# A change to a kernel

A Trainium2 kernel in raw Bass. Each change is traced through the code before it is run; then its result is given, and at the end why.

## The kernel

This version passes the check below. Parts that the changes do not touch are left out, as marked.

~~~python
from contextlib import ExitStack
import numpy as np
import concourse.bass as bass
from concourse import mybir
F32 = mybir.dt.float32
F32R = mybir.dt.float32r
U32 = mybir.dt.uint32
ALU = mybir.AluOpType
ACT = mybir.ActivationFunctionType
AX_X = mybir.AxisListType.X
P = 128
BANK = 512
H = 16
HD = 32
HP = P // HD
DCA = 16
# ... lines 17 to 21 left out
class Units:
    def __init__(self, banks, steps):
        self.place, self.slope, self.first = {}, {}, {}
        base = [0] * banks
        for step, names, first_b, times in steps:
            per = [len(range(k, len(names), banks)) for k in range(banks)]
            for n, name in enumerate(names):
                self.place[step, name] = (n % banks, base[n % banks] + n // banks)
            self.slope[step], self.first[step] = per, first_b
            base = [base[k] + per[k] * times for k in range(banks)]
    def bank(self, step, name):
        return self.place[step, name][0]
    def count(self, step, name, b):
        k, n = self.place[step, name]
        return (b - self.first[step]) * self.slope[step][k] + n
def wait(eng, sem, value):
    if not isinstance(value, int) or value > 0:
        eng.wait_ge(sem, value)
def bass_xattn_moe(nc, x, ctx, Wq, bq, Wk, bk, Wv, bv, Wdca, bdca, qn_w, qn_b, kn_w, kn_b,
                   kd_w, kd_b, Wo, bo, gate_W, W1, b1, W2, b2, out):
# ... lines 42 to 55 stand in the diff
    KEYS = ctx.shape[1] - DCA
    T = S // P
    KC = D // P
    CC = KD // P
    NC = 2
    CK = KEYS // NC
    G = H // HP
    HH = H // 2
    W = 2 * HD
# ... lines 65 to 70 stand in the diff
    ctx_main = ctx[:, 0:KEYS, :].rearrange("b (c p) d -> b p c d", p=CK)
    def sem(name):
# ... lines 73 to 81 stand in the diff
    bo_b = sb("bo_b", [P, D])
    affine = sb("affine", [P, 6])
    sel = sb("sel", [2 * H, 2, P], F32R)
    own = sb("own", [P, HP])
    mask = sb("mask", [P, 2, HH * HD])
# ... lines 87 to 107 stand in the diff
    mxa, den, ld, lt = (sb(n, [P, T, 2 * H]) for n in ("mxa", "den", "ld", "lt"))
    nm = sb("nm", [P, T, H])
    ed = sb("ed", [P, T, H, DCA])
# ... lines 111 to 113 left out
    kdT = sb("kdT", [P, G, B * DCA])
# ... lines 115 to 117 left out
    wdca = pt[0][:, :, :].rearrange("p a n -> p (a n)").rearrange("p (c n) -> p c n", c=CC)
    spare = pt[1][:, :, :].rearrange("p a n -> p (a n)")
    bd_b = spare[:, 0:2 * D]
# ... lines 121 to 134 stand in the diff
    ln_st, ln_ag, ln_rs, xh_rdy = sem("ln_st"), sem("ln_ag"), sem("ln_rs"), sem("xh_rdy")
    sq_rdy, var_rdy, rstd, norm = sem("sq_rdy"), sem("var_rdy"), sem("rstd"), sem("norm")
    split = sem("split")
    ctx_rdy = sem("ctx_rdy")
    res_rdy, kd_rdy, vbd_rdy = sem("res_rdy"), sem("kd_rdy"), sem("vbd_rdy")
    d_max, d_exp, d_den = sem("d_max"), sem("d_exp"), sem("d_den")
    g_max, ln_rdy, lt_rdy, sh_hi = sem("g_max"), sem("ln_rdy"), sem("lt_rdy"), sem("sh_hi")
    GEMM = ["Q0", "Q1", "KV00", "KV01", "KV10", "KV11"]
    BODY = ["SD", "WO0", "XT0", "XT1", "CT", "Q0", "Q1", "KV00", "KV01", "KV10", "KV11", "WO1",
            "LT", "QT0", "QT1", "SDT", "KT0", "KT1", "PV0", "PV1", "PV2", "PV3"]
# ... lines 145 to 152 stand in the diff
        ("tail", WOUT, B, 1)])
    DOES_ATTN, DOES_PROJ, DOES_WO = ("first", "body", "last"), ("pro", "first", "body"), (
        "body", "last", "tail")
    def begin(eng, step, name, b):
        wait(eng, evac[u.bank(step, name)], u.count(step, name, b))
        return ring[u.bank(step, name)]
    def taken(step, name):
        return evac[u.bank(step, name)]
    def wait_full(eng, step, name, b):
        eng.wait_ge(full[u.bank(step, name)], u.count(step, name, b) + 1)
        return ring[u.bank(step, name)]
    def wait_evac(eng, step, name, b):
        eng.wait_ge(evac[u.bank(step, name)], u.count(step, name, b) + 1)
    def walk(eng, body):
# ... lines 167 to 169 left out
            body("body", 2 * i + 1, 1)
            body("body", 2 * i + 2, 0)
        body("body", B - 3, 1)
# ... lines 173 to 182 stand in the diff
        half = kv1[par][0:CK, (k - T) // 2, (k - T) % 2, :, 0:HD]
        return half.rearrange("p (g h) d -> p g h d", h=HP)
    def packed_k(k):
        c, half = (k - T) // 2, (k - T) % 2
        return heads(kn[0:CK, c, half * HH * HD:(half + 1) * HH * HD])
    def squares(n, values):
        return sq[n % 2][0:values.shape[0], 0:values.shape[1] * P].rearrange(
            "p (g h d) -> p g h d", h=HP, d=HD)
    def squares_of_head(k, values):
        return vs[0:values.shape[0], k, 0:values.shape[1] * HP].rearrange("p (g h) -> p g h", h=HP)
# ... lines 193 to 216 stand in the diff
            rows = vd_dram[b].unsqueeze(0) if isinstance(b, int) else vd_dram[bass.ds(b, 1)]
            sp.dma_start(vrep[:, :], rows.broadcast_to([HH, DCA, D])).then_inc(vr_ld, 16)
        def stack_parts(b, par, n):
            tensor, hi, lo, order, done = ((QS, q_hi, q_lo, (0, 2, 1), q_in),
                                           (KS, k_hi, k_lo, (0, 1, 2), k_in))[n]
            sp.wait_ge(split, 4 * b + 2 * n + 2)
            dst = tensor[par][:, :, :, :].rearrange("p h g n -> p h (g n)")
            for part, blk in zip((hi, hi, lo), order):
                sp.dma_start(dst[blk * HD:(blk + 1) * HD, :, :].bitcast(F32),
# ... lines 226 to 240 stand in the diff
                    sp.dma_start(QS[par][row:row + 1, :, :, :].rearrange("p h g n -> p (h g) n").bitcast(F32),
                                 part[0:H, :].bitcast(F32)).then_inc(sh_in, 16)
            if step in DOES_WO:
                wait_evac(sp, step, "WO0", b)
                wait_evac(sp, step, "WO1", b)
                sp.dma_start(x2_dram[b - 1], xres[:, :, :]).then_inc(x2_st, 16)
            if step in DOES_PROJ:
                stack_parts(b + 1, 1 - par, 0)
            if step in DOES_WO:
# ... lines 250 to 257 stand in the diff
        sel32 = sq[0][0:2 * H, 0:2 * P]
        pool.memset(ident[:, :], 0.0).then_inc(const, 1)
        pool.memset(sel32, 0.0).then_inc(const, 1)
        pool.memset(mask[:, :, :], 1.0).then_inc(const, 1)
        pool.memset(neg_half[:, :], -0.5).then_inc(const, 1)
        pool.memset(eps_ln[:, :], EPS_LN).then_inc(const, 1)
        pool.memset(scratch[:, :], 0.0).then_inc(const, 1)
        pool.wait_ge(const, 6)
        pool.affine_select(out=ident[:, :], in_=ident[:, :], compare_op=ALU.not_equal, fill=1.0,
                           base=0, pattern=[[-1, P]], channel_multiplier=1).then_inc(const, 1)
        sel_v = sel32.rearrange("j (a h k) -> j (a h) k", a=2, h=HH)
        pool.affine_select(out=sel_v, in_=sel_v, compare_op=ALU.not_equal, fill=1.0, base=-H,
                           pattern=[[-1, H], [0, DCA]], channel_multiplier=1).then_inc(const, 1)
        for a in range(2):
            m = mask[:, a, :].rearrange("p (h d) -> p h d", h=HH)
            pool.affine_select(out=m, in_=m, compare_op=ALU.is_ge, fill=0.0, base=0,
                               pattern=[[-DCA, HH], [0, HD]], channel_multiplier=1).then_inc(const, 1)
        pool.wait_ge(const, 10)
        for a in range(2):
            m = mask[:, a, :].rearrange("p (h d) -> p h d", h=HH)
# ... lines 278 to 289 stand in the diff
                pool.tensor_tensor(rs[:, :], mv[:, :, 1], eps_ln[:, :], ALU.add).then_inc(ln_rs, 1)
                pool.wait_ge(ln_rs, 2 * (b + 1) + 1)
# ... lines 292 to 301 stand in the diff
            if step in DOES_PROJ:
                pool.wait_ge(vr_ld, 16 * (b + 2))
                if step in DOES_ATTN:
                    pool.wait_ge(full[u.bank(step, "PV3")], u.count(step, "PV3", b) + 1)
                pool.tensor_tensor(vbd[:, :], vrep[:, :], mask[:, :, :].rearrange("p a n -> p (a n)"),
                                   ALU.mult).then_inc(vbd_rdy, 1)
        walk(pool, body)
# ... lines 309 to 340 stand in the diff
                bank = begin(pe, step, f"XT{j}", b)
                for k in range(2):
                    for t in range(T):
                        last = pe.transpose(bank[:, (k * T + t) * P:(k * T + t + 1) * P],
                                            xh[:, t, (2 * j + k) * P:(2 * j + k + 1) * P], ident[:, :])
                last.then_inc(full[u.bank(step, f"XT{j}")], 1)
            pe.wait_ge(c_ld, 16 * (b + 2))
# ... lines 348 to 352 left out
            last.then_inc(full[u.bank(step, "CT")], 1)
        def project(step, b, k):
            name = GEMM[k]
            bank = begin(pe, step, name, b)
# ... lines 357 to 368 stand in the diff
                                     start=(cc == 0), stop=(cc == CC - 1))
# ... lines 370 to 376 stand in the diff
                                        q1[:, t, 2 * j + g, :, :].rearrange("p d h -> p (d h)"),
# ... lines 378 to 384 stand in the diff
                    for c in range(NC):
                        last = pe.transpose(bank[:, g * KEYS + c * CK:g * KEYS + (c + 1) * CK],
                                            kn[0:CK, c, (2 * j + g) * P:(2 * j + g + 1) * P],
                                            ident[0:CK, 0:CK])
                last.then_inc(full[u.bank(step, f"KT{j}")], 1)
        def dca_scores(step, b, par):
            bank = begin(pe, step, "SD", b)
            pe.wait_ge(split, 4 * b + 1)
# ... lines 393 to 440 left out
        def values(step, b, par, g):
# ... lines 442 to 463 left out
        def body(step, b, par):
            attn, proj, wout = step in DOES_ATTN, step in DOES_PROJ, step in DOES_WO
# ... lines 466 to 490 left out
                q_transposes(step, b, 0)
                q_transposes(step, b, 1)
            if attn:
# ... lines 494 to 501 stand in the diff
                for g in range(3):
                    values(step, b, par, g)
                    if g < 2:
# ... lines 505 to 509 left out
    def _(act):
        for c in range(ND):
            act.dma_start(ydca[:, c, :],
# ... lines 513 to 519 stand in the diff
                           ACT.Copy).then_inc(taken(step, name), 1)
        def square(step, b, name, n, values):
            wait_evac(act, step, name, b)
            wait(act, var_rdy, 2 * (n - 1))
            act.activation(squares(n, values), values, ACT.Square, scale=HD ** -0.5).then_inc(sq_rdy, 1)
        def affine_out(step, b, name, dst, cols, n):
            bank = wait_full(act, step, name, b)
# ... lines 527 to 539 stand in the diff
            for i in range(HP):
                h = i * G + quad
                s = sc[k % 2][:, i // 2, (i % 2) * KEYS:(i % 2 + 1) * KEYS]
# ... lines 543 to 545 left out
        def probabilities(step, b, p):
# ... lines 547 to 549 left out
                wait_full(act, step, f"PV{g - 2}", b)
            act.activation(pt[g % 2][0:CK, (p % 2) * 2:(p % 2) * 2 + 2, :], sc[p % 2][0:CK, :, :],
# ... lines 552 to 563 stand in the diff
            if proj:
                copy_out(step, b, "XT0", xT[:, 0:2, :], 2 * S)
                copy_out(step, b, "XT1", xT[:, 2:4, :], 2 * S)
# ... lines 567 to 588 left out
            if attn:
# ... lines 590 to 592 left out
                act.activation(ld[:, :, :], den[:, :, :], ACT.Ln).then_inc(ln_rdy, 1)
# ... lines 594 to 597 left out
            if attn:
                bank = wait_full(act, step, "SDT", b)
                act.activation(pdt[:, :, :], bank[:, :].rearrange("p (a n) -> p a n", a=2), ACT.Exp,
# ... lines 601 to 645 stand in the diff
            dve.wait_ge(rstd, n + 1)
# ... lines 647 to 665 stand in the diff
                dve.bn_stats(st6[:, t, :], xin[:, t, :]).then_inc(ln_st, 1)
            dve.wait_ge(ln_st, T * (b + 2))
# ... lines 668 to 684 left out
        def bias_out(step, b, k, par):
            bank = wait_full(dve, step, GEMM[k], b)
            if k < T:
                dst, bias, rows = q_values(k), by_head(bq_b[:, :]), P
            else:
                c, half = (k - T) // 2, (k - T) % 2
                dst = kv1[par][0:CK, c, half, :, :].rearrange("p h w -> p (h w)")
                bias, rows = bkv_b[0:CK, half * D:(half + 1) * D], CK
            made = by_head(bank[:, :]) if k < T else bank[0:rows, :]
# ... lines 694 to 702 left out
        def dca_keys(b):
            shape = [P, G, HP, DCA]
            dve.tensor_tensor(kdb[:, :, :].rearrange("p g (h k) -> p g h k", h=HP),
                              kdT[:, :, bass.ts(b, DCA)].unsqueeze(2).broadcast_to(shape),
                              own[:, :].unsqueeze(1).unsqueeze(3).broadcast_to(shape),
                              ALU.mult).then_inc(kd_rdy, 1)
        def ctx_out(step, b, g):
            bank = wait_full(dve, step, f"PV{g}", b)
            dve.tensor_copy(ot[:, g, :], bank[:, 0:S]).then_inc(taken(step, f"PV{g}"), 1)
        def residual(step, b, t):
            if t == 0:
                dve.wait_ge(res_rdy, b)
# ... lines 715 to 725 stand in the diff
                values = head_norm_values(k, 1 - par)
                normalise(k, n + k, values, values if k < T else packed_k(k))
            def var(k):
# ... lines 729 to 734 stand in the diff
                dve.tensor_reduce(mxa[:, :, H:2 * H], s, AX_X, ALU.max).then_inc(d_max, 1)
                dve.wait_ge(d_max, b + 1)
                dve.tensor_tensor(ed[:, :, :, :], s, mxa[:, :, H:2 * H].unsqueeze(3).broadcast_to(
# ... lines 738 to 743 stand in the diff
                group_max(b, 0)
                group_max(b, 1)
                dve.wait_ge(d_exp, b + 1)
                dve.tensor_reduce(den[:, :, H:2 * H], ed[:, :, :, :], AX_X, ALU.add).then_inc(d_den, 1)
# ... lines 748 to 784 left out
            if attn:
                bank = wait_full(dve, step, "LT", b)
                dve.tensor_copy(s_hi[:, :], bank[0:2 * H, 0:S]).then_inc(sh_hi, 1)
                dve.wait_ge(sh_hi, b + 1)
                dve.tensor_tensor(s_lo[:, :], bank[0:2 * H, 0:S], s_hi[:, :].bitcast(F32),
                                  ALU.subtract).then_inc(taken(step, "LT"), 1)
            if proj:
                var(5)
                for k in range(3, 6):
                    scale(k)
# ... lines 795 to 815 stand in the diff
    def sem(name):
        return stack.enter_context(nc.semaphore(name))
# ... lines 818 to 825 stand in the diff
    neg_half, eps_ln = sb("f_neg_half", [P, T]), sb("f_eps_ln", [P, T])
    ones = sb("f_ones", [P, 1])
# ... lines 828 to 831 left out
    xh = sb("f_xh", [P, T, D])
    xT = [sb(f"f_xT_{part}", [P, KC, S], F32R) for part in ("hi", "lo")]
# ... lines 834 to 841 left out
    hT = [sb(f"hT_{part}", [P, TOP, FC, S], F32R) for part in ("hi", "lo")]
    HI, LO = 0, 1
    PASSES = ((HI, HI), (HI, LO), (LO, HI))
    ring = [stack.enter_context(nc.psum_tensor(f"f_ring{i}", [P, BANK], F32)) for i in range(8)]
# ... lines 846 to 852 stand in the diff
    h_rdy, res = sem("h_rdy"), sem("res")
    x_hi, h_hi = sem("x_hi"), sem("h_hi")
    BODY = ["H0", "H1", "H2", "XS", "H3", "HT0", "GT", "XT0", "HT1", "HR", "XT1", "OUT0", "OUT1"]
# ... lines 856 to 859 left out
    def begin(eng, step, name, b):
        wait(eng, evac[u.bank(step, name)], u.count(step, name, b))
        return ring[u.bank(step, name)]
    def taken(step, name):
        return evac[u.bank(step, name)]
    def wait_full(eng, step, name, b):
        eng.wait_ge(full[u.bank(step, name)], u.count(step, name, b) + 1)
        return ring[u.bank(step, name)]
    def wait_evac(eng, step, name, b):
        eng.wait_ge(evac[u.bank(step, name)], u.count(step, name, b) + 1)
# ... lines 870 to 884 left out
    def _(sp):
        sp.dma_start(x2[0][:, :, :], x2_dram[0]).then_inc(x_ld[0], 16)
        for c in range(KC):
# ... lines 888 to 902 stand in the diff
                    sp.wait_ge(res, 2 * T * (b - 1) + T)
                sp.dma_start(x2[1 - par][:, :, :], x2_dram[b + 1]).then_inc(x_ld[1 - par], 16)
            if step in ("body", "last"):
                wait_evac(sp, "body", f"OUT{T - 1}", b - 1)
                sp.dma_start(out_t[b - 1], xo[:, :, :]).then_inc(o_st, 16)
            if step == "last":
                wait_evac(sp, step, f"OUT{T - 1}", b)
                sp.dma_start(out_t[B - 1], xo[:, :, :]).then_inc(o_st, 16)
# ... lines 911 to 913 left out
    def _(pool):
# ... lines 915 to 934 left out
    def _(pe):
# ... lines 936 to 1028 left out
                for t in range(T):
                    output(step, b, ex, t)
        walk(pe, body)
# ... lines 1032 to 1038 stand in the diff
            ffn, nxt = step in DOES_FFN, step in DOES_NEXT
            if ffn:
                for n in range(len(PAIRS)):
# ... lines 1042 to 1044 left out
                    if n == 3 and nxt:
                        bank = wait_full(act, step, "XS", b)
                        act.activation(xsum[:, :], bank[:, 0:KC], ACT.Copy).then_inc(taken(step, "XS"), 1)
# ... lines 1048 to 1068 left out
            if step == "pro":
                for n in range(NE):
                    high_parts(n)
        walk(act, body)
# ... lines 1073 to 1078 stand in the diff
                last = dve.tensor_tensor(whole, whole.bitcast(F32), hi.bitcast(F32), ALU.subtract)
            last.then_inc(w_lo, 1)
        def body(step, b, par, half):
# ... lines 1082 to 1108 left out
            if ffn:
# ... lines 1110 to 1122 left out
                for t in range(T):
                    bank = ring[u.bank(step, f"HT{t}")]
                    for e in range(TOP):
                        dve.wait_ge(h_hi, 6 * b + 2 * t + 2)
                        part = (slice(None), e, slice(0, FC - 1), slice(t * P, (t + 1) * P))
# ... lines 1128 to 1189 left out
    for i, (shape, dtype) in enumerate(_OUTS):
# ... lines 1191 to 1196 left out
~~~

## The check

Each version is built for the chip and then run in the instruction-level simulator with its race detector on. The run must end, and the outputs must be finite and agree with the reference within bounds. A version can fail by a data race, a semaphore race, a deadlock, NaN or inf, wrong values, a read of memory that it has not written, or a refusal by the build. The simulator fills memory that was never written with NaN and refuses most reads of bytes that still belong to an earlier tile.

## Change 1, to the kernel above

~~~diff
--- before.py
+++ after.py
@@ -42,14 +42,57 @@
     B, S, D = x.shape
     x2_dram = nc.dram_tensor("x2_scratch", (B, P, S // P, D), F32, kind="Internal").ap()
     vd_dram = nc.dram_tensor("vdca_scratch", (B, DCA, D), F32, kind="Internal").ap()
-    with ExitStack() as stack:
-        attention_phase(nc, stack, x, ctx, Wq, bq, Wk, bk, Wv, bv, Wdca, bdca, qn_w, qn_b, kn_w,
-                        kn_b, kd_w, kd_b, Wo, bo, x2_dram, vd_dram)
-    with ExitStack() as stack:
-        ffn_phase(nc, stack, x2_dram, gate_W, W1, b1, W2, b2, out)
+    with ExitStack() as outer:
+        with ExitStack() as stack:
+            early = early_buffers(nc, stack, x, ctx)
+        moe = MoeWeights(nc, outer, W1, W2)
+        with ExitStack() as stack:
+            attention_phase(nc, stack, early, moe, x, ctx, Wq, bq, Wk, bk, Wv, bv, Wdca, bdca, qn_w,
+                            qn_b, kn_w, kn_b, kd_w, kd_b, Wo, bo, x2_dram, vd_dram)
+        with ExitStack() as stack:
+            ffn_phase(nc, stack, moe, x2_dram, gate_W, W1, b1, W2, b2, out)
+def early_buffers(nc, stack, x, ctx):
+    _, S, D = x.shape
+    KD, KEYS = ctx.shape[2], ctx.shape[1] - DCA
+    T, KC, CC, G, NC = S // P, D // P, KD // P, H // HP, 2
+    buffers = {}
+    for name, shape, dt in (
+        ("wq", [P, KC, D], F32), ("wkv", [P, CC, 2 * D], F32),
+        ("xin", [P, T, D], F32), ("xh", [P, T, D], F32), ("xT", [P, KC, S], F32),
+        ("cin", [P, NC, KD], F32), ("cT", [P, CC, KEYS], F32),
+        ("q1", [P, T, G, HD, HP], F32),
+        ("kf", [P, G, KEYS], F32),
+        ("q_hi", [P, G, S], F32R), ("q_lo", [P, G, S], F32R),
+        ("k_hi", [P, G, KEYS], F32R), ("k_lo", [P, G, KEYS], F32R),
+        ("kv1_0", [P, NC, 2, H // 2, 2 * HD], F32), ("qf0", [P, G, S], F32),
+    ):
+        buffers[name] = stack.enter_context(nc.sbuf_tensor(name, shape, dt))
+    return buffers
+class MoeWeights:
+    def __init__(self, nc, stack, W1, W2):
+        self.NE, self.D, self.FF = W1.shape
+        self.W1, self.W2 = W1, W2
+        self.FC = -(-self.FF // P)
+        self.FR = self.FF - (self.FC - 1) * P
+        self.first = stack.enter_context(
+            nc.sbuf_tensor("w1_lo", [P, self.NE, self.D // P, self.FF], F32R))
+        self.second = stack.enter_context(
+            nc.sbuf_tensor("w2_lo", [P, self.NE, self.FC, self.D], F32R))
+        self.loaded = [stack.enter_context(nc.semaphore(f"moe_ld{n}")) for n in range(2 * self.NE)]
+    def load(self, eng, n):
+        e, FC, FR = n % self.NE, self.FC, self.FR
+        if n < self.NE:
+            eng.dma_start(self.first[:, e, :, :].bitcast(F32),
+                          self.W1[e].rearrange("(c p) f -> p c f", p=P)).then_inc(self.loaded[n], 16)
+            return
+        eng.dma_start(self.second[:, e, 0:FC - 1, :].bitcast(F32),
+                      self.W2[e, 0:(FC - 1) * P].rearrange("(c p) n -> p c n", p=P)
+                      ).then_inc(self.loaded[n], 16)
+        eng.dma_start(self.second[0:FR, e, FC - 1, :].bitcast(F32),
+                      self.W2[e, (FC - 1) * P:self.FF]).then_inc(self.loaded[n], 16)
 def carry_wait(dve, scratch):
     return dve.tensor_copy(scratch[:, 0:1], scratch[:, 1:2])
-def attention_phase(nc, stack, x, ctx, Wq, bq, Wk, bk, Wv, bv, Wdca, bdca, qn_w, qn_b, kn_w, kn_b,
+def attention_phase(nc, stack, early, moe, x, ctx, Wq, bq, Wk, bk, Wv, bv, Wdca, bdca, qn_w, qn_b, kn_w, kn_b,
                     kd_w, kd_b, Wo, bo, x2_dram, vd_dram):
     B, S, D = x.shape
     KD = ctx.shape[2]
@@ -65,6 +108,7 @@
     BLK = 3 * HD
     ST = BLK + 2
     STACKED = 3 * 16
+    EARLY_LOADS = 4
     ND = 2
     BD = B // ND
     x_t = x.rearrange("b (t p) d -> b p t d", p=P)
@@ -73,9 +117,9 @@
         return stack.enter_context(nc.semaphore(name))
     def sb(name, shape, dt=F32):
         return stack.enter_context(nc.sbuf_tensor(name, shape, dt))
+    wq, wkv, xin, xh, xT, cin, cT, q1, kf, q_hi, q_lo, k_hi, k_lo = (
+        early[n] for n in "wq wkv xin xh xT cin cT q1 kf q_hi q_lo k_hi k_lo".split())
     ident = sb("ident", [P, P])
-    wq = sb("wq", [P, KC, D])
-    wkv = sb("wkv", [P, CC, 2 * D])
     wo = sb("wo", [P, KC, D])
     bq_b = sb("bq_b", [P, D])
     bkv_b = sb("bkv_b", [P, 2 * D])
@@ -87,21 +131,12 @@
     neg_half = sb("neg_half", [P, H])
     eps_ln = sb("eps_ln", [P, T])
     scratch = sb("scratch", [P, 2])
-    xin = sb("xin", [P, T, D])
-    xh = sb("xh", [P, T, D])
-    xT = sb("xT", [P, KC, S])
     kn = xh
-    cin = sb("cin", [P, NC, KD])
-    cT = sb("cT", [P, CC, KEYS])
     xres = sb("xres", [P, T, D])
-    q1 = sb("q1", [P, T, G, HD, HP])
-    kv1 = [sb(f"kv1_{i}", [P, NC, 2, HH, W]) for i in range(2)]
+    kv1 = [early["kv1_0"], sb("kv1_1", [P, NC, 2, HH, W])]
     sq = [sb(f"sq{i}", [P, D]) for i in range(2)]
     vs = sb("vs", [P, 6, H])
-    qf = [sb(f"qf{i}", [P, G, S]) for i in range(2)]
-    kf = sb("kf", [P, G, KEYS])
-    q_hi, q_lo = sb("q_hi", [P, G, S], F32R), sb("q_lo", [P, G, S], F32R)
-    k_hi, k_lo = sb("k_hi", [P, G, KEYS], F32R), sb("k_lo", [P, G, KEYS], F32R)
+    qf = [early["qf0"], sb("qf1", [P, G, S])]
     QS = [sb(f"QS{i}", [ST, HP, G, S], F32R) for i in range(2)]
     KS = [sb(f"KS{i}", [ST, HP, G, KEYS], F32R) for i in range(2)]
     st6, mv, rs = sb("st6", [P, T, 6]), sb("mv", [P, T, 2]), sb("rs", [P, T])
@@ -121,14 +156,17 @@
     ydca = spare[:, 2 * D:2 * D + ND * KD].rearrange("p (c n) -> p c n", c=ND)
     ydT = spare[:, 3 * D:3 * D + CC * ND * P].rearrange("p (c n) -> p c n", c=CC)
     vdca = ot[:, :, :].rearrange("p a n -> p (a n)").rearrange("p (c n) -> p c n", c=ND)
-    wsum = vs[:, :, :].rearrange("p a n -> p (a n)")
+    dk = kv1[1][:, :, :, :, :].rearrange("p c a h w -> p (c a h w)")
+    wsum = den[:, :, :].rearrange("p t n -> p (t n)")
     ring = [stack.enter_context(nc.psum_tensor(f"ring{i}", [P, BANK], F32)) for i in range(4)]
     sc = [stack.enter_context(nc.psum_tensor(f"sc{i}", [P, 2, BANK], F32)) for i in range(2)]
     full = [sem(f"full{i}") for i in range(4)]
     evac = [sem(f"evac{i}") for i in range(4)]
     sc_full = [sem(f"sc_full{i}") for i in range(2)]
     sc_evac = [sem(f"sc_evac{i}") for i in range(2)]
-    w_ld, y_ld, x_ld, c_ld, r_ld, vr_ld = (sem(n) for n in "w_ld y_ld x_ld c_ld r_ld vr_ld".split())
+    wq_ld, wkv_ld, b_ld, wd_ld, wo_ld, af_ld = (
+        sem(n) for n in "wq_ld wkv_ld b_ld wd_ld wo_ld af_ld".split())
+    y_ld, x_ld, c_ld, r_ld, vr_ld = (sem(n) for n in "y_ld x_ld c_ld r_ld vr_ld".split())
     q_in, k_in, sh_in = sem("q_in"), sem("k_in"), sem("sh_in")
     x2_st, vd_st = sem("x2_st"), sem("vd_st")
     const, ones, prep = sem("const"), sem("ones"), sem("prep")
@@ -145,8 +183,8 @@
     ATTN = ["SD", "LT", "SDT", "PV0", "PV1", "PV2", "PV3"]
     WOUT = ["WO0", "WO1"]
     u = Units(4, [
-        ("dca", ["YT", "DK0", "DV0", "DK1", "DV1", "KD0", "KD1"], 0, 1),
-        ("pro", [n for n in BODY if n not in ATTN + WOUT], -1, 1),
+        ("pro", [n for n in BODY if n not in ATTN + WOUT + ["KT0", "KT1"]] + [
+            "YT", "DK0", "DV0", "DK1", "DV1", "KT0", "KT1", "KD0", "KD1"], -1, 1),
         ("first", [n for n in BODY if n not in WOUT], 0, 1),
         ("body", BODY, 1, B - 2),
         ("last", [n for n in BODY if n in ATTN + WOUT], B - 1, 1),
@@ -173,10 +211,14 @@
         body("body", B - 2, 0)
         body("last", B - 1, 1)
         body("tail", B, 0)
+    def norms(step, b):
+        return 0 if step == "pro" else ND + 6 * (b + 1)
     def heads(packed):
         return packed.rearrange("p (g d h) -> p g h d", d=HD, h=HP)
     def q_values(k):
         return q1[:, k, :, :, :].rearrange("p g d h -> p g h d")
+    def dca_values(c):
+        return heads(dk[:, c * D:(c + 1) * D])
     def head_norm_values(k, par):
         if k < T:
             return q_values(k)
@@ -193,24 +235,23 @@
     block = stack.enter_context(nc.Block())
     @block.sync
     def _(sp):
-        for dst, src in (
-            (wdca, Wdca.rearrange("(c p) n -> p c n", p=P)),
-            (bd_b, bdca.partition_broadcast(P)),
-            (wq[:, :, :], Wq.rearrange("(c p) n -> p c n", p=P)),
-            (wkv[:, :, 0:D], Wk.rearrange("(c p) n -> p c n", p=P)),
-            (wkv[:, :, D:2 * D], Wv.rearrange("(c p) n -> p c n", p=P)),
-            (bq_b[:, :], bq.partition_broadcast(P)),
-            (bkv_b[:, 0:D], bk.partition_broadcast(P)),
-            (bkv_b[:, D:2 * D], bv.partition_broadcast(P)),
-            (bo_b[:, :], bo.partition_broadcast(P)),
-            (wo[:, :, :], Wo.rearrange("(c p) n -> p c n", p=P)),
-        ):
-            sp.dma_start(dst, src).then_inc(w_ld, 16)
-        for c in range(ND):
-            wait_evac(sp, "dca", f"DV{c}", 0)
-            sp.dma_start(vd_dram[c * BD:(c + 1) * BD].rearrange("b k n -> (b k) n"),
-                         vdca[:, c, :]).then_inc(vd_st, 16)
-        sp.wait_ge(vd_st, 16 * ND)
+        sp.dma_start(xin[:, :, :], x_t[0]).then_inc(x_ld, 16)
+        sp.dma_start(wq[:, :, :], Wq.rearrange("(c p) n -> p c n", p=P)).then_inc(wq_ld, 16)
+        sp.dma_start(cin[0:CK, :, :], ctx_main[0]).then_inc(c_ld, 16)
+        sp.dma_start(wkv[:, :, 0:D], Wk.rearrange("(c p) n -> p c n", p=P)).then_inc(wkv_ld, 16)
+        sp.dma_start(wkv[:, :, D:2 * D], Wv.rearrange("(c p) n -> p c n", p=P)).then_inc(wkv_ld, 16)
+        for dst, src in ((bq_b[:, :], bq), (bkv_b[:, 0:D], bk), (bkv_b[:, D:2 * D], bv)):
+            sp.dma_start(dst, src.partition_broadcast(P)).then_inc(b_ld, 16)
+        sp.dma_start(wdca, Wdca.rearrange("(c p) n -> p c n", p=P)).then_inc(wd_ld, 16)
+        sp.dma_start(bd_b, bdca.partition_broadcast(P)).then_inc(wd_ld, 16)
+        sp.dma_start(wo[:, :, :], Wo.rearrange("(c p) n -> p c n", p=P)).then_inc(wo_ld, 16)
+        sp.dma_start(bo_b[:, :], bo.partition_broadcast(P)).then_inc(wo_ld, 16)
+        def store_vdca():
+            for c in range(ND):
+                wait_evac(sp, "pro", f"DV{c}", -1)
+                sp.dma_start(vd_dram[c * BD:(c + 1) * BD].rearrange("b k n -> (b k) n"),
+                             vdca[:, c, :]).then_inc(vd_st, 16)
+            sp.wait_ge(vd_st, 16 * ND)
         def load_vrep(b):
             if not isinstance(b, int) or b != 0:
                 sp.wait_ge(vbd_rdy, b)
@@ -226,15 +267,19 @@
                              part[:, :, :].rearrange("p g n -> p (g n)").bitcast(F32)).then_inc(done, 16)
         def body(step, b, par):
             if step in DOES_PROJ:
-                if step == "pro":
-                    sp.dma_start(xin[:, :, :], x_t[0]).then_inc(x_ld, 16)
-                    sp.dma_start(cin[0:CK, :, :], ctx_main[0]).then_inc(c_ld, 16)
                 if not (isinstance(b, int) and b + 2 >= B):
                     sp.wait_ge(xh_rdy, T * (b + 2))
                     sp.dma_start(xin[:, :, :], x_t[b + 2]).then_inc(x_ld, 16)
                     wait_full(sp, step, "CT", b)
                     sp.dma_start(cin[0:CK, :, :], ctx_main[b + 2]).then_inc(c_ld, 16)
-                load_vrep(b + 1)
+                if step != "pro":
+                    load_vrep(b + 1)
+            if step == "last":
+                sp.wait_ge(ctx_rdy, B - 1)
+                sp.wait_ge(q_in, STACKED * B)
+                sp.wait_ge(k_in, STACKED * B)
+                for n in range(EARLY_LOADS):
+                    moe.load(sp, n)
             if step in DOES_ATTN:
                 wait_evac(sp, step, "LT", b)
                 for row, part in ((BLK, s_hi), (BLK + 1, s_lo)):
@@ -250,8 +295,14 @@
                 sp.wait_ge(x2_st, 16 * b)
             if step in DOES_ATTN:
                 sp.dma_start(xres[:, :, :], x_t[b]).then_inc(r_ld, 16)
+            if step == "last":
+                for n in range(EARLY_LOADS, 2 * moe.NE):
+                    moe.load(sp, n)
             if step in DOES_PROJ:
                 stack_parts(b + 1, 1 - par, 1)
+            if step == "pro":
+                store_vdca()
+                load_vrep(0)
         walk(sp, body)
     @block.gpsimd
     def _(pool):
@@ -278,12 +329,15 @@
             pool.affine_select(out=m, in_=m, compare_op=ALU.is_ge, fill=0.0, base=DCA - 1,
                                pattern=[[DCA, HH], [0, HD]], channel_multiplier=-1).then_inc(const, 1)
         pool.tensor_copy(sel[:, :, :].rearrange("j a p -> j (a p)"), sel32).then_inc(const, 1)
+        for i in range(2):
+            wait(pool, ones, i)
+            pool.wait_ge(const, 13)
+            pool.memset(KS[i][BLK:ST, :, :, :].bitcast(F32), 1.0).then_inc(ones, 1)
+        pool.wait_ge(ones, 2)
         def root(k, n, rows, heads):
             w = vs[0:rows, k, 0:heads]
             pool.wait_ge(var_rdy, 2 * (n + 1))
             pool.tensor_tensor(w, w, neg_half[0:rows, 0:heads], ALU.pow).then_inc(rstd, 1)
-        for c in range(ND):
-            root(c, c, P, H)
         def body(step, b, par):
             if step in DOES_PROJ:
                 pool.wait_ge(ln_ag, T * (b + 2))
@@ -292,10 +346,13 @@
                 pool.tensor_tensor(rs[:, :], rs[:, :], neg_half[:, 0:T], ALU.pow).then_inc(ln_rs, 1)
             if step in DOES_PROJ:
                 for k in range(6):
-                    root(k, ND + 6 * (b + 1) + k, P if k < T else CK, H if k < T else HH)
+                    root(k, norms(step, b) + k, P if k < T else CK, H if k < T else HH)
+            if step == "pro":
+                for c in range(ND):
+                    root(c, 6 + c, P, H)
             if step in DOES_ATTN:
                 pool.wait_ge(r_ld, 16 * (b + 1))
-                pool.wait_ge(w_ld, 16 * 16)
+                pool.wait_ge(wo_ld, 32)
                 pool.tensor_tensor(xres[:, :, :], xres[:, :, :],
                                    bo_b[:, :].unsqueeze(1).broadcast_to([P, T, D]),
                                    ALU.add).then_inc(res_rdy, 1)
@@ -309,32 +366,34 @@
     @block.tensor
     def _(pe):
         pe.wait_ge(const, 13)
-        pe.wait_ge(y_ld, 16 * ND)
-        bank = begin(pe, "dca", "YT", 0)
-        for cc in range(CC):
+        def project_dca():
+            pe.wait_ge(y_ld, 16 * ND)
+            bank = begin(pe, "pro", "YT", -1)
+            for cc in range(CC):
+                for c in range(ND):
+                    last = pe.transpose(bank[:, (cc * ND + c) * P:(cc * ND + c + 1) * P],
+                                        ydca[:, c, cc * P:(cc + 1) * P], ident[:, :])
+            last.then_inc(full[u.bank("pro", "YT")], 1)
+            wait_evac(pe, "pro", "YT", -1)
+            pe.wait_ge(prep, 14)
             for c in range(ND):
-                last = pe.transpose(bank[:, (cc * ND + c) * P:(cc * ND + c + 1) * P],
-                                    ydca[:, c, cc * P:(cc + 1) * P], ident[:, :])
-        last.then_inc(full[u.bank("dca", "YT")], 1)
-        wait_evac(pe, "dca", "YT", 0)
-        pe.wait_ge(prep, 14)
-        for c in range(ND):
-            for half, name in enumerate((f"DK{c}", f"DV{c}")):
-                bank = begin(pe, "dca", name, 0)
-                for cc in range(CC):
-                    last = pe.matmul(bank[:, :], ydT[:, cc, c * P:(c + 1) * P],
-                                     wdca[:, cc, half * D:(half + 1) * D],
-                                     start=(cc == 0), stop=(cc == CC - 1))
-                last.then_inc(full[u.bank("dca", name)], 1)
-        for j in range(2):
-            bank = begin(pe, "dca", f"KD{j}", 0)
-            pe.wait_ge(norm, ND)
-            for g in range(2):
-                for c in range(ND):
-                    last = pe.transpose(bank[:, (g * ND + c) * P:(g * ND + c + 1) * P],
-                                        q1[:, c, 2 * j + g, :, :].rearrange("p d h -> p (d h)"),
-                                        ident[:, :])
-            last.then_inc(full[u.bank("dca", f"KD{j}")], 1)
+                for half, name in enumerate((f"DK{c}", f"DV{c}")):
+                    bank = begin(pe, "pro", name, -1)
+                    for cc in range(CC):
+                        last = pe.matmul(bank[:, :], ydT[:, cc, c * P:(c + 1) * P],
+                                         wdca[:, cc, half * D:(half + 1) * D],
+                                         start=(cc == 0), stop=(cc == CC - 1))
+                    last.then_inc(full[u.bank("pro", name)], 1)
+        def dca_k_transposes():
+            for j in range(2):
+                bank = begin(pe, "pro", f"KD{j}", -1)
+                pe.wait_ge(norm, 6 + ND)
+                for g in range(2):
+                    for c in range(ND):
+                        first = c * D + (2 * j + g) * P
+                        last = pe.transpose(bank[:, (g * ND + c) * P:(g * ND + c + 1) * P],
+                                            dk[:, first:first + P], ident[:, :])
+                last.then_inc(full[u.bank("pro", f"KD{j}")], 1)
         def x_transposes(step, b):
             pe.wait_ge(xh_rdy, T * (b + 2))
             for j in range(2):
@@ -357,12 +416,16 @@
             if k < T:
                 wait_evac(pe, step, "XT0", b)
                 wait_evac(pe, step, "XT1", b)
+                if step == "pro":
+                    pe.wait_ge(prep, 2)
                 for kc in range(KC):
                     last = pe.matmul(bank[:, :], xT[:, kc, k * P:(k + 1) * P], wq[:, kc, :],
                                      start=(kc == 0), stop=(kc == KC - 1))
             else:
                 c, half = (k - T) // 2, (k - T) % 2
                 wait_evac(pe, step, "CT", b)
+                if step == "pro":
+                    pe.wait_ge(prep, 4)
                 for cc in range(CC):
                     last = pe.matmul(bank[0:CK, :], cT[:, cc, c * CK:(c + 1) * CK],
                                      wkv[:, cc, half * D:(half + 1) * D],
@@ -370,7 +433,7 @@
             last.then_inc(full[u.bank(step, name)], 1)
         def q_transposes(step, b, j):
             bank = begin(pe, step, f"QT{j}", b)
-            pe.wait_ge(norm, ND + 6 * (b + 1) + T)
+            pe.wait_ge(norm, norms(step, b) + T)
             for g in range(2):
                 for t in range(T):
                     last = pe.transpose(bank[:, g * S + t * P:g * S + (t + 1) * P],
@@ -378,7 +441,7 @@
                                         ident[:, :])
             last.then_inc(full[u.bank(step, f"QT{j}")], 1)
         def k_transposes(step, b):
-            pe.wait_ge(norm, ND + 6 * (b + 2))
+            pe.wait_ge(norm, norms(step, b) + 6)
             for j in range(2):
                 bank = begin(pe, step, f"KT{j}", b)
                 for g in range(2):
@@ -494,8 +557,13 @@
                 dca_scores_t(step, b, par)
                 scores_t(b, par, 0)
                 scores_t(b, par, 1)
+            if step == "pro":
+                project_dca()
             if proj:
                 k_transposes(step, b)
+            if step == "pro":
+                dca_k_transposes()
+                pe.wait_ge(wo_ld, 32)
             if attn:
                 scores_t(b, par, 2)
                 scores_t(b, par, 3)
@@ -513,7 +581,7 @@
                           ctx[c * BD:(c + 1) * BD, KEYS:KEYS + DCA, :]).then_inc(y_ld, 16)
         for n, vec in enumerate((qn_w, qn_b, kn_w, kn_b, kd_w, kd_b)):
             act.dma_start(affine[:, n:n + 1], vec.unsqueeze(1).unsqueeze(2).broadcast_to([HD, HP, 1]),
-                          allow_slow_non_contiguous=True).then_inc(w_ld, 16)
+                          allow_slow_non_contiguous=True).then_inc(af_ld, 16)
         def copy_out(step, b, name, dst, cols):
             bank = wait_full(act, step, name, b)
             act.activation(dst, bank[:, 0:cols].rearrange("p (a n) -> p a n", a=dst.shape[1]),
@@ -527,13 +595,8 @@
             act.activation(dst, bank[:, 0:cols].rearrange("p (a n) -> p a n", a=2), ACT.Identity,
                            bias=affine[:, n + 1:n + 2], scale=affine[:, n:n + 1]
                            ).then_inc(taken(step, name), 1)
-        copy_out("dca", 0, "YT", ydT, CC * ND * P)
-        act.wait_ge(w_ld, 16 * 16)
         act.wait_ge(const, 13)
-        for c in range(ND):
-            square("dca", 0, f"DK{c}", c, q_values(c))
-        for j in range(2):
-            affine_out("dca", 0, f"KD{j}", kdT[:, 2 * j:2 * j + 2, :], 2 * ND * P, 4)
+        act.wait_ge(af_ld, 16 * 6)
         def exps(b, k):
             act.wait_ge(g_max, 16 * b + 2 * k + 2)
             t, quad = k // G, k % G
@@ -552,12 +615,8 @@
                            ACT.Exp, scale=SCALE).then_inc(sc_evac[p % 2], 1)
         def body(step, b, par):
             attn, proj = step in DOES_ATTN, step in DOES_PROJ
-            n = ND + 6 * (b + 1)
             def sq_unit(k):
-                values = head_norm_values(k, 1 - par)
-                wait_evac(act, step, GEMM[k], b)
-                act.wait_ge(var_rdy, 2 * (n + k - 1))
-                act.activation(squares(k, values), values, ACT.Square, scale=HD ** -0.5).then_inc(sq_rdy, 1)
+                square(step, b, GEMM[k], norms(step, b) + k, head_norm_values(k, 1 - par))
             if attn:
                 wait_evac(act, step, "SD", b)
                 act.activation(ed[:, :, :, :], ed[:, :, :, :], ACT.Exp, scale=SCALE).then_inc(d_exp, 1)
@@ -601,45 +660,48 @@
                                scale=SCALE).then_inc(taken(step, "SDT"), 1)
                 probabilities(step, b, 0)
                 probabilities(step, b, 1)
+            if step == "pro":
+                copy_out("pro", -1, "YT", ydT, CC * ND * P)
+                for c in range(ND):
+                    square("pro", -1, f"DK{c}", 6 + c, dca_values(c))
             if proj:
                 wait(act, split, 4 * (b + 1))
                 affine_out(step, b, "KT0", kf[:, 0:2, :], 2 * KEYS, 2)
                 affine_out(step, b, "KT1", kf[:, 2:4, :], 2 * KEYS, 2)
+            if step == "pro":
+                for j in range(2):
+                    affine_out("pro", -1, f"KD{j}", kdT[:, 2 * j:2 * j + 2, :], 2 * ND * P, 4)
             if attn:
                 for p in range(2, 8):
                     probabilities(step, b, p)
         walk(act, body)
     @block.vector
     def _(dve):
-        for i in range(2):
-            dve.memset(KS[i][BLK:ST, :, :, :].bitcast(F32), 1.0).then_inc(ones, 1)
-        dve.wait_ge(w_ld, 16 * 16)
         dve.wait_ge(const, 13)
-        heads = (
-            wdca[:, 0, 0:D].rearrange("p (h d) -> p h d", d=HD),
-            wdca[:, 1, 0:D].rearrange("p (h d) -> p h d", d=HD),
-            bd_b[:, 0:D].rearrange("p (h d) -> p h d", d=HD),
-            wq[:, :, :].rearrange("p c (h d) -> p (c h) d", d=HD),
-            wkv[:, :, :].rearrange("p c (h w) -> p (c h) w", w=W)[:, :, 0:HD],
-            bq_b[:, :].rearrange("p (h d) -> p h d", d=HD),
+        per_head = (
+            (wq_ld, 16, wq[:, :, :].rearrange("p c (h d) -> p (c h) d", d=HD)),
+            (wkv_ld, 32, wkv[:, :, :].rearrange("p c (h w) -> p (c h) w", w=W)[:, :, 0:HD]),
+            (b_ld, 48, bq_b[:, :].rearrange("p (h d) -> p h d", d=HD)),
+            (b_ld, 48, bkv_b[:, :].rearrange("p (h w) -> p h w", w=W)[:, :, 0:HD]),
+            (wd_ld, 32, wdca[:, 0, 0:D].rearrange("p (h d) -> p h d", d=HD)),
+            (wd_ld, 32, wdca[:, 1, 0:D].rearrange("p (h d) -> p h d", d=HD)),
+            (wd_ld, 32, bd_b[:, 0:D].rearrange("p (h d) -> p h d", d=HD)),
         )
-        bk_heads = bkv_b[:, :].rearrange("p (h w) -> p h w", w=W)[:, :, 0:HD]
-        for n, w in enumerate(heads + (bk_heads,)):
+        def centre(n):
+            loaded, count, w = per_head[n]
+            dve.wait_ge(loaded, count)
             sums = wsum[:, 0:w.shape[1]]
             dve.tensor_reduce(sums, w, AX_X, ALU.add).then_inc(prep, 1)
             dve.wait_ge(prep, 2 * n + 1)
             dve.scalar_tensor_tensor(w, sums.unsqueeze(2).broadcast_to(w.shape), -1.0 / HD, w,
                                      ALU.mult, ALU.add).then_inc(prep, 1)
             dve.wait_ge(prep, 2 * n + 2)
-        dve.tensor_reduce(own[:, :], ident[:, :].rearrange("p (d h) -> p h d", h=HP), AX_X,
-                          ALU.add).then_inc(prep, 1)
-        dve.wait_ge(prep, 15)
         def by_head(columns):
             return columns.rearrange("p (g h d) -> p g h d", h=HP, d=HD)
         def sum_squares(k, n, values):
             dve.wait_ge(sq_rdy, n + 1)
             w = squares_of_head(k, values)
-            dve.tensor_reduce(w, squares(k, values), AX_X, ALU.add).then_inc(var_rdy, 1)
+            dve.tensor_reduce(w, squares(n, values), AX_X, ALU.add).then_inc(var_rdy, 1)
             dve.wait_ge(var_rdy, 2 * n + 1)
             dve.tensor_scalar(w, w, EPS_QK, None, ALU.add).then_inc(var_rdy, 1)
         def normalise(k, n, values, normal):
@@ -647,19 +709,16 @@
             w = squares_of_head(k, values)
             dve.tensor_tensor(normal, values, w.unsqueeze(3).broadcast_to(values.shape),
                               ALU.mult).then_inc(norm, 1)
-        for c in range(ND):
-            for dst, name, half in ((q_values(c), f"DK{c}", 0), (vdca[:, c, :], f"DV{c}", 1)):
-                bank = wait_full(dve, "dca", name, 0)
-                made, bias = bank[:, :], bd_b[:, half * D:(half + 1) * D]
-                if half == 0:
-                    made, bias = by_head(made), by_head(bias)
-                dve.tensor_tensor(dst, made, bias, ALU.add).then_inc(taken("dca", name), 1)
-        for c in range(ND):
-            sum_squares(c, c, q_values(c))
-        for c in range(ND):
-            normalise(c, c, q_values(c), q_values(c))
-        dve.wait_ge(norm, ND)
-        dve.wait_ge(vd_st, 16 * ND)
+        def dca_units():
+            for c in range(ND):
+                for dst, name, half in ((dca_values(c), f"DK{c}", 0), (vdca[:, c, :], f"DV{c}", 1)):
+                    bank = wait_full(dve, "pro", name, -1)
+                    made, bias = bank[:, :], bd_b[:, half * D:(half + 1) * D]
+                    if half == 0:
+                        made, bias = by_head(made), by_head(bias)
+                    dve.tensor_tensor(dst, made, bias, ALU.add).then_inc(taken("pro", name), 1)
+            for c in range(ND):
+                sum_squares(c, 6 + c, dca_values(c))
         def row_stats(b):
             dve.wait_ge(x_ld, 16 * (b + 2))
             for t in range(T):
@@ -715,11 +774,9 @@
             bank = wait_full(dve, step, f"WO{t}", b)
             dve.tensor_tensor(xres[:, t, :], bank[:, :], xres[:, t, :],
                               ALU.add).then_inc(taken(step, f"WO{t}"), 1)
-        for c in range(ND):
-            wait_evac(dve, "dca", f"KD{c}", 0)
         def body(step, b, par):
             attn, proj, wout = step in DOES_ATTN, step in DOES_PROJ, step in DOES_WO
-            n = ND + 6 * (b + 1)
+            n = norms(step, b)
             def bias(k):
                 bias_out(step, b, k, 1 - par)
             def scale(k):
@@ -729,6 +786,8 @@
                 sum_squares(k, n + k, head_norm_values(k, 1 - par))
             if proj:
                 row_stats(b)
+            if step == "pro":
+                centre(0)
             if attn:
                 bank = wait_full(dve, step, "SD", b)
                 s = bank[:, :].rearrange("p (t h k) -> p t h k", t=T, h=H)
@@ -738,6 +797,9 @@
                     [P, T, H, DCA]), ALU.subtract).then_inc(taken(step, "SD"), 1)
             if proj:
                 row_norm(b)
+            if step == "pro":
+                for k in range(1, 7):
+                    centre(k)
             if wout:
                 residual(step, b, 0)
             if attn:
@@ -795,21 +857,33 @@
                 split_parts(step, b, 0, ("QT0", "QT1"), qf[1 - par], q_hi, q_lo, q_in)
                 if attn:
                     wait_evac(dve, step, "SDT", b)
-                dca_keys(b + 1)
+                    dca_keys(b + 1)
+            if step == "pro":
+                dve.tensor_reduce(own[:, :], ident[:, :].rearrange("p (d h) -> p h d", h=HP), AX_X,
+                                  ALU.add).then_inc(prep, 1)
+                dve.wait_ge(prep, 15)
+                dca_units()
+            if proj:
                 split_parts(step, b, 2, ("KT0", "KT1"), kf, k_hi, k_lo, k_in)
+            if step == "pro":
+                for c in range(ND):
+                    normalise(c, 6 + c, dca_values(c), dca_values(c))
+                for c in range(ND):
+                    wait_evac(dve, "pro", f"KD{c}", -1)
+                dca_keys(0)
+                dve.wait_ge(vd_st, 16 * ND)
             if attn:
                 for g in range(G):
                     ctx_out(step, b, g)
                 wait_evac(dve, step, f"PV{G - 1}", b)
                 carry_wait(dve, scratch).then_inc(ctx_rdy, 1)
         walk(dve, body)
-def ffn_phase(nc, stack, x2_dram, gate_W, W1, b1, W2, b2, out):
+def ffn_phase(nc, stack, moe, x2_dram, gate_W, W1, b1, W2, b2, out):
     B, _, T, D = x2_dram.shape
     NE, _, FF = W1.shape
     S = T * P
     KC = D // P
-    FC = -(-FF // P)
-    FR = FF - (FC - 1) * P
+    FC, FR = moe.FC, moe.FR
     TOP = 2
     PAIRS = [(t, e) for t in range(T) for e in range(TOP)]
     out_t = out.rearrange("b (t p) d -> b p t d", p=P)
@@ -818,8 +892,8 @@
     def sb(name, shape, dt=F32):
         return stack.enter_context(nc.sbuf_tensor(name, shape, dt))
     ident = sb("f_ident", [P, P])
-    w1 = [sb(f"w1_{part}", [P, NE, KC, FF], F32R) for part in ("hi", "lo")]
-    w2 = [sb(f"w2_{part}", [P, NE, FC, D], F32R) for part in ("hi", "lo")]
+    w1 = [sb("w1_hi", [P, NE, KC, FF], F32R), moe.first]
+    w2 = [sb("w2_hi", [P, NE, FC, D], F32R), moe.second]
     b1_b = sb("b1_b", [P, NE, FF])
     b2_b = sb("b2_b", [P, NE, D])
     gate = sb("gate", [P, KC, NE])
@@ -846,7 +920,7 @@
     full = [sem(f"f_full{i}") for i in range(8)]
     evac = [sem(f"f_evac{i}") for i in range(8)]
     g_ld, o_st, x_ld = sem("g_ld"), sem("o_st"), [sem("f_x_ld0"), sem("f_x_ld1")]
-    w_ld = [sem(f"f_w_ld{n}") for n in range(2 * NE)]
+    b_ld = sem("f_b_ld")
     w_hi, w_lo = sem("w_hi"), sem("w_lo")
     const, ln_st, ln_ag, ln_rs, xh_rdy = (sem("f_" + n) for n in "const ln_st ln_ag ln_rs xh_rdy".split())
     g_log, g_pick, g_pow, g_val = sem("g_log"), sem("g_pick"), sem("g_pow"), sem("g_val")
@@ -888,15 +962,9 @@
             sp.dma_start(gate[:, c, :], gate_W[:, c * P:(c + 1) * P].rearrange("e p -> p e"),
                          allow_slow_non_contiguous=True).then_inc(g_ld, 16)
         for e in range(NE):
-            sp.dma_start(w1[LO][:, e, :, :].bitcast(F32),
-                         W1[e].rearrange("(c p) f -> p c f", p=P)).then_inc(w_ld[e], 16)
-            sp.dma_start(b1_b[:, e, :], b1[e].partition_broadcast(P)).then_inc(w_ld[e], 16)
+            sp.dma_start(b1_b[:, e, :], b1[e].partition_broadcast(P)).then_inc(b_ld, 16)
         for e in range(NE):
-            sp.dma_start(w2[LO][:, e, 0:FC - 1, :].bitcast(F32),
-                         W2[e, 0:(FC - 1) * P].rearrange("(c p) n -> p c n", p=P)).then_inc(w_ld[NE + e], 16)
-            sp.dma_start(w2[LO][0:FR, e, FC - 1, :].bitcast(F32),
-                         W2[e, (FC - 1) * P:FF]).then_inc(w_ld[NE + e], 16)
-            sp.dma_start(b2_b[:, e, :], b2[e].partition_broadcast(P)).then_inc(w_ld[NE + e], 16)
+            sp.dma_start(b2_b[:, e, :], b2[e].partition_broadcast(P)).then_inc(b_ld, 16)
         def body(step, b, par, half):
             if step in ("first", "body"):
                 if step == "body":
@@ -1032,7 +1100,7 @@
     @block.scalar
     def _(act):
         def high_parts(n):
-            act.wait_ge(w_ld[n], 16 * (2 if n < NE else 3))
+            act.wait_ge(moe.loaded[n], 16 * (1 if n < NE else 2))
             for whole, hi in weights(n):
                 act.activation(hi, whole.bitcast(F32), ACT.Copy).then_inc(w_hi, 1)
         def body(step, b, par, half):
@@ -1073,6 +1141,7 @@
     @block.vector
     def _(dve):
         dve.wait_ge(const, 8)
+        dve.wait_ge(b_ld, 16 * 2 * NE)
         def low_parts(n):
             dve.wait_ge(w_hi, n + 1 if n < NE else NE + 2 * (n - NE + 1))
             for whole, hi in weights(n):
~~~

### Trace

1. Hunks in order.
- Top level: `early_buffers` allocates 15 SBUF tensors in a stack that closes at once. `MoeWeights` then allocates `w1_lo`, `w2_lo` and the semaphores `moe_ld{n}` in `outer`.
- `EARLY_LOADS = 4` is new. `wq`, `wkv`, `xin`, `xh`, `xT`, `cin`, `cT`, `q1`, `kf`, the q/k hi/lo parts, `kv1[0]` and `qf[0]` now come from `early`.
- `dk` is a new alias of `kv1[1]`. `wsum` moves from `vs` to `den`. `w_ld` splits into six semaphores.
- `Units`: step "dca" is merged into "pro". `norms` and `dca_values` are new.
- SP: loads are reordered, `store_vdca` and `load_vrep(0)` move to the end of "pro", and `moe.load` runs in "last".
- Pool: takes over the `KS` memsets, the DCA roots move into "pro", and `wo_ld` is waited on.
- PE: `project_dca`, `dca_k_transposes`, and new `prep` and `norm` counts.
- ACT: `af_ld`, `sq_unit` goes through `square`, and the DCA units move into "pro".
- DVE: `centre(n)`, `dca_units`, `squares(n, ...)`, and `dca_keys(0)` moves.
- FFN: `w1[LO]` and `w2[LO]` come from `moe`, with `b_ld` and new `moe.loaded` counts.

2. Shapes. H·HD = 512 = D. T = 2, since GEMM has Q0 and Q1, so S = 256 and KC = 4. G = 4, HH = 8, W = 64. `wdca[:, 0]` and `wdca[:, 1]` indicate CC = 2.

3. Is `wsum` wide enough? `den` is `[P, T, 2 * H]`, so `wsum = den[:, :, :].rearrange("p t n -> p (t n)")` has 2·32 = 64 columns. The old `vs` view had 6·16 = 96. `centre` takes `sums = wsum[:, 0:w.shape[1]]`.
- n = 0: `wq` as "(c h) d" gives KC·16 = 64 rows, which fits exactly.
- n = 1: `wkv` with w = 64 gives CC·(1024/64) = 32.
- n = 2, 3: 16 each. n = 4 to 6: 16 each.

All slices are in bounds. `den` is first written as `den` in step "first", after the DVE's `dve.wait_ge(prep, 15)`. The ACT half of `den` comes from the exps, which wait on `g_max` from the DVE in that later step. The reuse is ordered.

4. Prep counts. `centre(n)` raises `prep` to 2n+2.
- Q matmuls wait `prep >= 2` (centre 0, `wq`).
- KV matmuls wait `prep >= 4` (centre 1, `wkv`).
- `project_dca` waits 14 (centre 6).
- `own` brings `prep` to 15.

Biases are centred on the DVE before `bias_out`, with waits inside `centre`. The DVE order is `row_stats`, `centre(0)`, `row_norm`, `centre(1..6)`, and none of these needs the PE. The load counts 16, 32, 48, 32 each equal the full number of DMAs on their semaphore.

5. Norm counts. "pro" uses n = 0..5, then DCA 6 and 7. Step "first" (b = 0) has `norms` = 2+6 = 8, so the sequence is contiguous.
- `q_transposes` in pro waits `norm >= 2`.
- `k_transposes` waits 6 in pro and 14 in first.
- `dca_k_transposes` waits 8.
- Pool roots run k = 0..5 and then `root(c, 6 + c, ...)`, waiting `var_rdy >= 14` and `>= 16`.

`square` at n = 0 and n = 1 skips its wait, because the values −2 and 0 are not positive. The `sq` parity is `n % 2` on both sides, and `norms` is even, so it equals `k % 2`. Is `sq[0]` still read as `sel32`? `act.wait_ge(const, 13)` precedes the body, and 13 includes the `sel` copy: 6+2+2+2+1.

`vs[:, 0]` is rewritten by `sum_squares(0, 6)` after `normalise(0, 0)` read it. The chain between them runs through `norm`, QT on the PE, DK0, the DVE and `sq_rdy`, so it is ordered.

6. Banks in "pro", four in rotation: XT0 0, XT1 1, CT 2, Q0 3, Q1 0, KV00 1, KV01 2, KV10 3, KV11 0, QT0 1, QT1 2, YT 3, DK0 0, DV0 1, DK1 2, DV1 3, KT0 0, KT1 1, KD0 2, KD1 3. The PE issues them in this order. Is there a cycle?
- YT needs KV10 evacuated by the DVE bias, and ACT copies YT after the QT outputs.
- DK0 to DV1 are evacuated in `dca_units`, before `split_parts(... KT ...)`.
- KT0 needs DK0 taken and `norm >= 6`, both already met.
- ACT squares DK0 and DK1 (waits `var_rdy` 10 and 12, both from main units), then handles KT.
- The DVE normalises 6 and 7 after the K split. The PE then does KD, ACT evacuates it, and the DVE runs `dca_keys(0)`.
- SP: the K `stack_parts` waits on `split`, then `store_vdca`. The DVE waits `vd_st` last.

No cycle forms.

7. `dk` aliases `kv1[1]`, which holds 2·2·8·64 = 2048 columns against the 1024 used. "pro" writes `kv1[1 - par]`, and "first" writes the other buffer. With body(2i+1) at par 1, "first" has par 0 and writes `kv1[1]`, so "pro" uses `kv1[0]`. The call for "pro" itself is left out. The writes in "first" follow the DVE's `wait_evac` on KD0 and KD1, hence they follow the PE's reads of `dk`.

8. Early-load overlap. The early stack is freed before `moe` allocates, so `w1_lo` and `w2_lo` take over its bytes by design. The early total per partition is about 8+8+4+4+4+2+(≤2)+4+(≤4)+4+4+(≤4)+(≤4)+8+4 KiB, roughly 66 to 68 KiB. NE and FF are not printed, so which expert covers which buffer cannot be computed.

Step "last" has b = B−1 and par 1, so it uses `kv1[1]`, `QS[1]` and `KS[1]`, all outside the early set. `kv1_0` and `qf0` belong to batch B−2. SP waits on three semaphores before the loads:
- `ctx_rdy >= B-1`: batch B−2's PV was evacuated, which follows the PE reads of `kv1[0]` and the earlier PE work of that step, including the transposes of `xh`, `q1` and `kn`.
- `q_in` and `k_in >= 48·B`: all stacking DMAs reading hi/lo have finished. These follow the DVE splits reading `qf` and `kf`.

The last loads into `xin` and `cin` were consumed in step B−2. `qf[0]`, written at par 1 (step B−3) and read for batch B−2, is covered by `ctx_rdy`. The write-after-read ordering holds on the printed lines.

9. Ownership of those bytes. Attention instructions use handles whose allocation was released, at addresses that now belong to `w1_lo` and `w2_lo`. Each early buffer is written under its own name before it is read. The FFN reads the low weights only after `moe.load` writes them, including only rows `0:FR` of the last chunk, through `weights`, which is left out. No printed read meets bytes last written under another name. Whether the builder accepts a released handle is not printed, and the Trainium skill does not say.

10. Removed blocks.
- The DVE memsets move to Pool. The `ones` wait of their consumer is left out. Pool's `pool.wait_ge(ones, 2)` precedes every `rstd` increment, which orders the PE transitively. The start partition is 96, with 2 partitions in SBUF.
- The pre-body waits for `vd_st` and KD reappear at the end of "pro".
- `wdca` and `ydT` alias `pt`, where ACT first writes probabilities in "first", after its KD waits. `bd_b` in `pt[1]` is read in `dca_units`, before the squares ACT waits on.
- `wo` is covered by `pe.wait_ge(wo_ld, 32)`.
- `vrep` is loaded after `vd_st >= 32`, and Pool waits `vr_ld >= 16`.

11. FFN. `moe.loaded` counts are 16 for W1 and 32 for W2, matching one and two DMAs. The biases wait 16·2·NE on the DVE. Any bias reader on another engine is left out. The attention peak grows only by however much `moe` exceeds the early set, and that total cannot be formed.

12. Weighing. No certain fault was found. The riskiest new access is `moe.load` writing over the early buffers in "last", closed by `sp.wait_ge(ctx_rdy, B - 1)` together with the `q_in` and `k_in` waits. The remaining risks are a build refusal (released handle or space) and an unseen reader in "last". The forecast is a pass, with moderate confidence.

Verdict before the run: it passes the check (chance of passing: 57 in 100).

### Result

The version passed the check.

## Why change 1 passed

A near version failed with a data race:

~~~text
RaceCondition: Serialization hazard (Pool instruction with Q7 core 6 writing SBUF partitions 96-111 then Pool instruction with Q7 core 0 writing SBUF partitions 96-111): the earlier instruction is Pool instruction #17 and engine Pool is only synchronized with Pool instructions through #15 when the current instruction issues; two Q7 cores both reading, or both writing, the same 16 SBUF partitions at the same time can corrupt data and hang the Pool engine (seen on trn2 hardware). Make the Pool engine wait for the earlier instruction's completion before it issues the current one.
Earlier instruction:
[cut]
~~~

From that version to this one:

~~~diff
--- before.py
+++ after.py
@@ -331,5 +331,8 @@
         pool.tensor_copy(sel[:, :, :].rearrange("j a p -> j (a p)"), sel32).then_inc(const, 1)
         for i in range(2):
+            wait(pool, ones, i)
+            pool.wait_ge(const, 13)
             pool.memset(KS[i][BLK:ST, :, :, :].bitcast(F32), 1.0).then_inc(ones, 1)
+        pool.wait_ge(ones, 2)
         def root(k, n, rows, heads):
             w = vs[0:rows, k, 0:heads]
~~~

The most fragile place was the `KS[i][BLK:ST, ...]` memsets, moved from VectorE to Pool. They start at partition `BLK` = 96. Q7 cores count from the operand's start partition, so core 0 writes partitions 96-111, as the message shows. In a 128-partition Pool instruction core 6 writes those partitions.

The deciding rule comes from the message: two Q7 cores writing the same 16 partitions at once can corrupt data and hang Pool. The message states the rule by partitions and names no tensor; no Pool instruction before these memsets writes `KS`, so the reported pair lies in different tensors. The Trainium skill, GPSIMD Engine Reference, states that consecutive Pool instructions are no barrier between cores.

In the near version the last printed wait before the memsets is `pool.wait_ge(const, 10)`. The two second-round `mask` `affine_select`s and the `sel` copy follow it. The copy spans 32 partitions from 0, so the earlier instruction #17 is likely a `mask` select. `pool.wait_ge(const, 13)` (6+2+2+2+1) waits for all three to complete and closes the hazard.

`pool.wait_ge(ones, 2)` likely closes the reverse pair, core 0's memset against core 6 in the 128-partition `rs` add (not run). `wait(pool, ones, i)` separates the two memsets; its removal alone was not run. In the original kernel VectorE did the memsets, so no Q7 pair existed. The simulator pass settles nothing about the chip.

The trace in hindsight. The trace missed the risk the near version exposes. Step 10 noted start partition 96 but never compared the memsets with their Pool neighbours or credited `pool.wait_ge(const, 13)`. Steps 4 to 8 carried the forecast, and their semaphore and bank counts hold.

Step 10 is false in "read in `dca_units`, before the squares ACT waits on". ACT's last square waits for DK1's evacuation and `var_rdy` 12, and the DV1 read of `bd_b` comes after DK1's. The ordering link is `norm >= 8`, then KD, then ACT's `affine_out`.

Steps 2, 3, 7, 8, 9, 10 and 11 rested partly on left-out lines or inferred shapes. The pass settles the released-handle and space doubts for the build.

To carry over. When an instruction moves onto Pool with a start partition other than 0, work out which Q7 core serves each 16 partitions. Then check that a completion wait or an explicit drain separates it from the Pool instructions before and after it that, from another core, read the partitions it reads or write the partitions it writes, even in different tensors.
